# A change to a kernel

A Trainium2 kernel in raw Bass. Each change is traced through the code before it is run; then its result is given, and at the end why.

## The inputs

The reference program's inputs, by name, type and shape:

~~~text
L0_attn_x: float32 [2, 1024, 256]
L0_attn_W_in: float32 [1344, 256]
L0_attn_conv_w: float32 [768, 4]
L0_attn_dt_bias: float32 [64]
L0_attn_A_log: float32 [64]
L0_attn_D: float32 [64]
L0_attn_norm_w: float32 [512]
L0_attn_W_out: float32 [256, 512]
L0_ffn_w_gate: float32 [256, 8]
L0_ffn_w_gate_up: float32 [8, 256, 256]
L0_ffn_w_down: float32 [8, 128, 256]
L0_ffn_w_sh_gate_up: float32 [256, 1024]
L0_ffn_w_sh_down: float32 [512, 256]
L1_attn_w_qkv: float32 [768, 256]
L1_attn_b_qkv: float32 [768]
L1_attn_w_out: float32 [256, 256]
L1_attn_b_out: float32 [256]
L1_ffn_w1: float32 [1024, 256]
L1_ffn_b1: float32 [1024]
L1_ffn_w2: float32 [256, 1024]
L1_ffn_b2: float32 [256]
L2_attn_ln_scale: float32 [256]
L2_attn_ln_bias: float32 [256]
L2_attn_mix_k: float32 [256]
L2_attn_mix_v: float32 [256]
L2_attn_mix_r: float32 [256]
L2_attn_time_first: float32 [256]
L2_attn_time_decay: float32 [256]
L2_attn_Wk: float32 [256, 256]
L2_attn_Wv: float32 [256, 256]
L2_attn_Wr: float32 [256, 256]
L2_attn_Wo: float32 [256, 256]
L2_ffn_wq_gate: int32 [704, 256]
L2_ffn_s_gate: float32 [704]
L2_ffn_wq_up: int32 [704, 256]
L2_ffn_s_up: float32 [704]
L2_ffn_wq_down: int32 [256, 704]
L2_ffn_s_down: float32 [256]
L3_attn_ln1_g: float32 [256]
L3_attn_ln1_b: float32 [256]
L3_attn_ln2_g: float32 [256]
L3_attn_ln2_b: float32 [256]
L3_attn_tm_g: float32 [256]
L3_attn_tm_b: float32 [256]
L3_attn_time_decay: float32 [256]
L3_attn_time_first: float32 [256]
L3_attn_Wk: float32 [256, 256]
L3_attn_Wv: float32 [256, 256]
L3_attn_Wr: float32 [256, 256]
L3_attn_Wo: float32 [256, 256]
L3_attn_bo: float32 [256]
L3_attn_cm_g: float32 [256]
L3_attn_cm_b: float32 [256]
L3_attn_Wck: float32 [256, 1024]
L3_attn_Wcv: float32 [1024, 256]
L3_attn_Wcr: float32 [256, 256]
L3_ffn_router_weight: float32 [8, 256]
L3_ffn_router_bias: float32 [8]
L3_ffn_gate_up_proj: float32 [8, 256, 512]
L3_ffn_gate_up_proj_bias: float32 [8, 512]
L3_ffn_down_proj: float32 [8, 256, 256]
L3_ffn_down_proj_bias: float32 [8, 256]
~~~

## The kernel

This version passes the check below. Parts that the changes do not touch are left out, as marked.

~~~python
from contextlib import ExitStack
import concourse.bass as bass
from concourse import mybir
from concourse.alu_op_type import AluOpType as ALU
F32 = mybir.dt.float32
BF16 = mybir.dt.bfloat16
I32 = mybir.dt.int32
U32 = mybir.dt.uint32
ACT = mybir.ActivationFunctionType
AX = mybir.AxisListType
P = 128
BATCH, SEQ, DIM = 2, 1024, 256
TOKENS = BATCH * SEQ
TILES = TOKENS // P
GROUP = 512
GT = GROUP // P
HALVES = SEQ // GROUP
DK = DIM // P
HID, HEADS, HEAD_P, STATE, CONV_K = 512, 64, 8, 128, 4
CONV_BLK = (HID + 2 * STATE) // P
Z_BLK = HID // P
D_IN = 2 * HID + 2 * STATE + HEADS
N_EXP = 8
SHARED = 4
# ... lines 25 to 43 left out
Q_BLK = -(-QH // P)
# ... lines 45 to 48 left out
    def __init__(self, sem, per, credit=0, base=0):
        self.sem, self.per, self.credit, self.base = sem, per, credit, base
    def grant(self, eng):
        eng.sem_inc(self.sem, self.credit)
    def done(self, trip, n=None):
        n = self.per - 1 if n is None else n
        return self.base + self.credit + trip * self.per + n + 1
# ... lines 56 to 61 left out
    def wait_room(self, pe, trip, n):
        pe.wait_ge(self.freed.sem, self.freed.room(trip, n))
    def wait_filled(self, eng, trip, n):
        eng.wait_ge(self.filled.sem, self.filled.done(trip, n))
# ... lines 66 to 70 left out
def layer0(nc, mem, ctx, io):
    sb, ps, sem = mem.scoped(ctx, "l0")
    BLK = 32
# ... lines 74 to 79 stand in the diff
    w, moe = mem.l0, mem.moe
    before = sb("before", [P, 1, P])
    after = sb("after", [P, P])
# ... lines 83 to 87 left out
    xa = sb("xa", [P, TILES, DIM])
# ... lines 89 to 110 left out
    until = sb("until", [P, NB - 1, P])
# ... lines 112 to 125 left out
    owner = sb("owner", [P, MOE_TILES], I32)
# ... lines 127 to 131 left out
    fill = flat[:, 0:P].rearrange("p (e t) -> p e t", e=N_EXP)
# ... lines 133 to 137 left out
    tables = [wide[:, (8 + i) * P:(9 + i) * P] for i in range(8)]
    lg, rank, chosen, first = [t.rearrange("p (t e) -> p t e", e=N_EXP) for t in tables[0:4]]
# ... lines 140 to 147 stand in the diff
    hmT = [xa[:, 4, i * P:(i + 1) * P] for i in range(2)]
    oe = [xa[:, 14 + i, :] for i in range(2)]
# ... lines 150 to 163 stand in the diff
        names += [("in", g, j) for j in range(CONV_BLK + Z_BLK)]
        for u in range(SHARED):
            names += [("gate", g, u), ("up", g, u)]
            if u > 0:
                names += [("down", g, 2 * u - 2), ("down", g, 2 * u - 1)]
        for c in range(NCH):
            for k in range(PIECES):
                for f in steps_at.get((g, c, k), []):
                    names += tile_jobs(f)
                if c == 0 and k % 2 == 1:
                    names.append(("down", g, 2 * SHARED - 2 + k // 2))
                if (c, k) == (NCH - 1, 1) and g + 1 < GROUPS:
                    names += [("xT", g + 1, i) for i in range(DK)]
    order = [(n, 4 + i % 3) for i, n in enumerate(names)]
# ... lines 178 to 184 stand in the diff
            order += [(("near", g, c), 0), (("state", g, c), 1), (("far", g, c), 1), (("y", g, c), 2), (("tok", g, c), 3)]
            if (g % HALVES, c) != (HALVES - 1, NCH - 1):
                order.append((("next", g, c), 3))
    jobs = Jobs(mem, banks, 1, order)
# ... lines 189 to 195 left out
    pre_ready = Event(sem("l0_pre_ready"), CONV_BLK)
    z_ready = Event(sem("l0_z_ready"), Z_BLK)
    conv_ready = Event(sem("l0_conv_ready"), CONV_BLK)
    xbc_ready = Event(sem("l0_xbc_ready"), CONV_BLK)
    silu_ready = Event(sem("l0_silu_ready"), SHARED)
    hid_ready = Event(sem("l0_hid_ready"), SHARED, credit=2)
# ... lines 202 to 208 left out
    bc_landed = [sem(f"l0_bc_landed{k}") for k in range(PIECES)]
    dd_ready = Event(sem("l0_dd_ready"), NCH * PIECES)
# ... lines 211 to 215 left out
    e_ready = Event(sem("l0_e_ready"), NCH * PIECES)
    m_ready = Event(sem("l0_m_ready"), NCH * PIECES)
    strip_done = Event(sem("l0_strip_done"), NCH * PIECES, credit=PIECES)
# ... lines 219 to 233 left out
    xgT_ready = Event(moe.xgT_ready, MOE_TILES)
    s_ready = Event(moe.s_ready, MOE_TILES)
    h_ready = Event(moe.h_ready, MOE_TILES)
    hT_ready = Event(moe.hT_ready, MOE_TILES)
    oe_ready = Event(moe.oe_ready, MOE_TILES)
    added = Event(moe.added, TILES)
    slots_in, slots_out = mem.slots_in, mem.slots_out
    block = ctx.enter_context(nc.Block())
    @block.sync
    def _(sp):
# ... lines 244 to 249 left out
        sp.dma_start(mem.cols[:, :], io["cols"]).then_inc(mem.col_ready, 16)
        sp.dma_start(w.sh_gate_up, io["w_sh_gate_up"].rearrange("(k p) n -> p k n", p=P)).then_inc(w.ffn_sem, 16)
        sp.dma_start(w.down[:, 0:SHARED, :], io["w_sh_down"].rearrange("(e p) n -> p e n", p=P)).then_inc(w.ffn_sem, 16)
# ... lines 253 to 260 left out
        sp.dma_start(w.gate_up,
                     io["w_gate_up"].rearrange("(ek p) f -> p ek f", p=P)).then_inc(w.moe_sem, 16)
        sp.dma_start(w.down[:, SHARED:, :], io["w_down"].rearrange("(e p) n -> p e n", p=P)).then_inc(w.moe_sem, 16)
# ... lines 264 to 274 left out
        def tile_step(f):
# ... lines 276 to 279 left out
            if 0 <= i < MOE_TILES:
                sp.wait_ge(oe_ready.sem, oe_ready.done(0, i))
                sp.dma_start(slots_out[i * P:(i + 1) * P, :], oe[i % 2]).then_inc(moe.oe_out[i % 2], 16)
        for g in range(GROUPS):
# ... lines 284 to 287 left out
            sp.wait_ge(lc_out, 16 * PIECES * (g + 1))
# ... lines 289 to 293 left out
            for c in range(NCH):
                if (g, c) == places[0][0:2]:
                    sp.wait_ge(moe.scattered, 16 * TOP_K * TILES)
# ... lines 297 to 303 left out
        jobs.wait_filled(sp, 0, ("gu", MOE_TILES - 1))
        sp.dma_start(l1.w2, io["w2T"].rearrange("(k p) n -> p k n", p=P)).then_inc(l1.sem, 16)
        jobs.wait_filled(sp, 0, ("in", GROUPS - 1, CONV_BLK + Z_BLK - 1))
        sp.dma_start(l1.w1, io["w1T"].rearrange("(k p) n -> p k n", p=P)).then_inc(l1.sem, 16)
    @block.tensor
    def _(pe):
        def mm(out, lhsT, rhs, start=True, stop=True, **kw):
            return nc.tensor.matmul(out, lhsT, rhs, start=start, stop=stop, **kw)
# ... lines 312 to 327 left out
        def in_proj(g, j):
            c0 = HID + j * P if j < CONV_BLK else (j - CONV_BLK) * P
            jobs.wait_room(pe, 0, ("in", g, j))
            for k in range(DK):
                last = mm(jobs.bank(("in", g, j)), w.win[:, k, c0:c0 + P], xnT[:, k, :], k == 0, k == DK - 1)
            jobs.fill(last, ("in", g, j))
        def sums(g):
            a_all = a[:, g * GT:(g + 1) * GT, :].rearrange("p c h -> p (c h)")
            jobs.wait_room(pe, 0, ("sums", g))
            mm(jobs.bank(("sums", g))[:, 0:256], within[:, :, :].rearrange("p q i -> p (q i)"), a_all)
            jobs.fill(mm(jobs.bank(("sums", g))[:, 256:512], before[:, 0, :], a_all), ("sums", g))
            jobs.wait_room(pe, 0, ("since", g))
            mm(jobs.bank(("since", g))[:, 0:256], until[:, 0, :], a_all)
            jobs.fill(mm(jobs.bank(("since", g))[:, 256:512], until[:, 1, :], a_all), ("since", g))
            jobs.wait_room(pe, 0, ("until", g))
            mm(jobs.bank(("until", g))[:, 0:256], until[:, 2, :], a_all)
            jobs.fill(mm(jobs.bank(("until", g))[:, 256:512], after[:, :], a_all), ("until", g))
            jobs.wait_room(pe, 0, ("all", g))
            jobs.fill(mm(jobs.bank(("all", g))[:, 0:256], ones[:, 0:P], a_all), ("all", g))
        def unit(g, u):
            for i, half in ((0, "gate"), (1, "up")):
                jobs.wait_room(pe, 0, (half, g, u))
                for k in range(DK):
                    last = mm(jobs.bank((half, g, u)), w.gu(u, k, i), xnT[:, k, :], k == 0, k == DK - 1)
                jobs.fill(last, (half, g, u))
        def down(g, n):
            u, t0 = n // 2, 2 * (n % 2)
            jobs.wait_room(pe, 0, ("down", g, n))
            pe.wait_ge(hid_ready.sem, hid_ready.done(g, u))
            for i in range(2):
                last = mm(jobs.bank(("down", g, n))[:, DIM * i:DIM * (i + 1)],
# ... lines 359 to 388 stand in the diff
                for k in range(DK):
# ... lines 390 to 395 stand in the diff
                last = nc.tensor.transpose(jobs.bank(("tok", g, c))[:, k * P:(k + 1) * P],
                                           xbc[:, k, c * P:(c + 1) * P], ident[:, :])
            jobs.fill(last, ("tok", g, c))
        def b_and_cb(g, c):
# ... lines 400 to 402 left out
            nc.tensor.transpose(bank[:, 0:P], xbc[:, 4, tok], ident[:, :])
            mm(bank[:, P:2 * P], xbc[:, 4, tok], xbc[:, 5, tok])
            for q in range(NB):
                part = slice(c * P + q * BLK, c * P + (q + 1) * BLK)
# ... lines 407 to 423 left out
        def near(g, c, k):
            n = c * PIECES + k
            if k == 0:
                pe.wait_ge(xp_ready.sem, xp_ready.done(g, c))
                jobs.wait_room(pe, 0, ("near", g, c))
            pe.wait_ge(m_ready.sem, m_ready.done(g, n))
            bank = jobs.bank(("near", g, c))
            for i in range(PH):
                h = k * PH + i
                last = mm(bank[32 * (h % 4):32 * (h % 4) + 32, (h // 4) * BLK:(h // 4 + 1) * BLK],
                          xp[:, h, :], e[:, k, i, :], skip_group_check=True)
            last.then_inc(strip_done.sem, 1)
# ... lines 436 to 449 left out
        def out_proj(g, c):
            if (g, c) == (0, 0):
                pe.wait_ge(wn_ready.sem, 1)
            pe.wait_ge(yg_ready.sem, yg_ready.done(g, c))
            pe.wait_ge(ysq_ready.sem, ysq_ready.done(g, c))
            jobs.wait_room(pe, 0, ("out", g, c))
            bank = jobs.bank(("out", g, c))
            for k in range(Z_BLK):
                mm(bank[:, 256:257], ysq[:, k, :], ones[:, 0:1], k == 0, k == Z_BLK - 1)
            for k in range(Z_BLK):
                last = mm(bank[:, 0:DIM], yg[:, k, :], w.out[:, k, :], k == 0, k == Z_BLK - 1)
            jobs.fill(last, ("out", g, c))
# ... lines 462 to 468 left out
        for g in range(1, GROUPS):
            for j in blocks[g - 1]:
                in_proj(0, j)
            pe.wait_ge(xa_ready.sem, xa_ready.done(0, g))
            turn_rows("early", g, xa[:, g * GT:(g + 1) * GT, :])
            side(g, xnT2)
        in_proj(0, CONV_BLK + Z_BLK - 1)
# ... lines 476 to 478 left out
        mm(jobs.bank("counts")[:, 0:P], prior, every)
# ... lines 480 to 490 stand in the diff
                if u == SHARED - 1:
# ... lines 492 to 495 left out
                if u > 0:
                    down(g, 2 * u - 2)
                    down(g, 2 * u - 1)
            for c in range(NCH):
                from_before(g, c)
                for k in range(PIECES):
# ... lines 502 to 506 left out
                    if c == 0 and k % 2 == 1:
                        down(g, 2 * SHARED - 2 + k // 2)
                    if k == 2 and c + 1 < NCH:
                        b_and_cb(g, c + 1)
                    if k == 3 and c > 0:
                        out_proj(g, c - 1)
                    if (c, k) == (NCH - 1, 1) and g + 1 < GROUPS:
# ... lines 514 to 520 stand in the diff
            jobs.wait_filled(act, 0, (name, g, 1))
            nc.scalar.activation(dst[:, 1, :], jobs.bank((name, g, 1)), ACT.Copy).then_inc(xnT_act.sem, 1)
            jobs.free(act.drain(), (name, g, 1))
        def in_proj(g, j):
            jobs.wait_filled(act, 0, ("in", g, j))
            if j < CONV_BLK:
                if j == 0 and g > 0:
                    act.wait_ge(conv_ready.sem, conv_ready.done(g - 1))
                nc.scalar.activation(pre[:, j, CONV_K - 1:], jobs.bank(("in", g, j)), ACT.Copy).then_inc(
                    pre_ready.sem, 1)
            else:
                if j == CONV_BLK and g > 0:
                    act.wait_ge(yg_ready.sem, yg_ready.done(g - 1))
                nc.scalar.activation(zs[:, j - CONV_BLK, :], jobs.bank(("in", g, j)), ACT.Silu).then_inc(
                    z_ready.sem, 1)
            jobs.free(act.drain(), ("in", g, j))
        def block_sums(g):
            jobs.wait_filled(act, 0, ("all", g))
            jobs.wait_filled(act, 0, ("sums", g))
            bank = jobs.bank(("sums", g))
            nc.scalar.activation(lc[:, :, :].rearrange("p c h -> p (c h)"), bank[:, 0:256], ACT.Copy).then_inc(
# ... lines 542 to 544 left out
            jobs.free(act.drain(), ("sums", g))
            for i, part in enumerate(("since", "until")):
                jobs.wait_filled(act, 0, (part, g))
                last = nc.scalar.activation(decay[:, 2 * i:2 * i + 2, :, :].rearrange("p s c h -> p (s c h)"),
                                            jobs.bank((part, g)), ACT.Exp)
                jobs.free(act.drain(), (part, g))
# ... lines 551 to 553 left out
            jobs.free(act.drain(), ("all", g))
# ... lines 555 to 571 left out
        def exps(g, c, k):
            n = c * PIECES + k
            part = bc[:, k, :, :]
            act.wait_ge(dd_ready.sem, dd_ready.done(g, n))
            nc.scalar.activation(part, part, ACT.Relu, scale=-1.0)
            act.drain()
            act.wait_ge(strip_done.sem, strip_done.room(g, n))
# ... lines 579 to 584 stand in the diff
                if i >= 2:
                    act.wait_ge(h_ready.sem, h_ready.done(0, i - 2))
                nc.scalar.activation(tanh[:, i % 2, :], jobs.bank(("gu", i))[:, 0:P], ACT.Tanh, scale=0.5).then_inc(
                    s_ready.sem, 1)
            if 0 <= f - 3 < MOE_TILES:
                i = f - 3
                jobs.wait_filled(act, 0, ("dn", i))
                if i >= 2:
# ... lines 593 to 605 stand in the diff
        act.wait_ge(mem.l0_row_ready, 16)
        nc.scalar.activation(exp_a[:, :], row("A_log"), ACT.Exp).then_inc(expa_ready.sem, 1)
        turned("xT", 0, xnT)
        blocks = ((0, 1, 2), (3, 4, 5), (6, 7, 8))
        for g in range(1, GROUPS):
            for j in blocks[g - 1]:
                in_proj(0, j)
# ... lines 613 to 615 left out
        in_proj(0, CONV_BLK + Z_BLK - 1)
# ... lines 617 to 620 left out
        act.drain()
        nc.scalar.activation(a[:, :, :], a[:, :, :], ACT.Ln, bias=1.0).then_inc(soft_ready.sem, 1)
# ... lines 623 to 631 stand in the diff
                if u < SHARED - 1:
                    conv_silu(g, 2 * u)
                    conv_silu(g, 2 * u + 1)
            act.wait_ge(hid_ready.sem, hid_ready.done(g, SHARED - 1))
# ... lines 636 to 638 left out
            for k in range(PIECES):
                exps(g, 0, k)
            for c in range(NCH):
# ... lines 642 to 648 left out
                act.wait_ge(strip_done.sem, strip_done.done(g, (c + 1) * PIECES - 1))
# ... lines 650 to 652 left out
                nc.scalar.activation(yd[:, :, :].rearrange("p a i -> p (a i)"), jobs.bank(("near", g, c)),
                                     ACT.Copy).then_inc(yd_ready.sem, 1)
                jobs.free(act.drain(), ("near", g, c))
                for f in steps_at.get((g, c, PIECES - 1), []):
                    tile_step(f)
# ... lines 658 to 664 stand in the diff
        nc.gpsimd.memset(mem.lower[:, :, :], 1.0)
        nc.gpsimd.memset(mem.ones[:, :], 1.0)
        nc.gpsimd.memset(mem.ident[:, :], 0.0)
        pool.drain()
        nc.gpsimd.affine_select(out=mem.ident[:, :], in_=mem.ident[:, :], compare_op=ALU.not_equal, fill=1.0,
# ... lines 670 to 710 left out
        pool.wait_ge(mem.col_ready, 16)
# ... lines 712 to 744 left out
        def scatter(t):
            if t == 0:
                pool.wait_ge(moe.slots_ready, 1)
                pool.wait_ge(cleared, 16 * CLEARS)
            for i in range(TOP_K):
                nc.gpsimd.indirect_dma_start(slots_in, bass.IndirectOffsetOnAxis(slot_u[:, i, t:t + 1], 0),
                                             xa[:, t, :], None).then_inc(moe.scattered, 16)
        def fetch(t):
            if t == 0:
# ... lines 754 to 789 stand in the diff
    def _(dve):
        def down_add(g, n):
            t0 = g * GT + 2 * (n % 2)
            dve.drain()
            jobs.wait_filled(dve, 0, ("down", g, n))
            xt = x[:, t0:t0 + 2, :].rearrange("p t d -> p (t d)")
            jobs.free(nc.vector.tensor_tensor(xt, jobs.bank(("down", g, n)), xt, ALU.add), ("down", g, n))
        def out_stats(g, c):
            jobs.wait_filled(dve, 0, ("out", g, c))
            nc.vector.tensor_scalar(yr[:, 0:1], jobs.bank(("out", g, c))[:, 256:257], 1.0 / HID, 1e-5, ALU.mult,
                                    ALU.add).then_inc(ssq_ready.sem, 1)
        def out_add(g, c):
            dve.drain()
            dve.wait_ge(yr_ready.sem, yr_ready.done(g, c))
            xt = x[:, g * GT + c, :]
            jobs.free(nc.vector.scalar_tensor_tensor(out=xt, in0=jobs.bank(("out", g, c))[:, 0:DIM], scalar=yr[:, 1:2],
                                                     in1=xt, op0=ALU.mult, op1=ALU.add), ("out", g, c))
# ... lines 807 to 916 left out
        def conv(g, j):
            dve.wait_ge(pre_ready.sem, pre_ready.done(g, j))
            nc.vector.tensor_scalar(xbc[:, j, :], pre[:, j, 0:GROUP], col("conv_w", j * CONV_K), None, ALU.mult)
            for i in range(1, CONV_K):
                dve.drain()
                nc.vector.scalar_tensor_tensor(out=xbc[:, j, :], in0=pre[:, j, i:i + GROUP],
                                               scalar=col("conv_w", j * CONV_K + i), in1=xbc[:, j, :],
                                               op0=ALU.mult, op1=ALU.add)
            if g % HALVES == HALVES - 1:
                nc.vector.memset(pre[:, j, 0:CONV_K - 1], 0.0)
            else:
                nc.vector.tensor_copy(pre[:, j, 0:CONV_K - 1], pre[:, j, GROUP:])
            dve.drain().then_inc(conv_ready.sem, 1)
# ... lines 930 to 956 left out
        def near(g, c, k):
            n = c * PIECES + k
            dve.wait_ge(e_ready.sem, e_ready.done(g, n))
            nc.vector.tensor_tensor(e[:, k, :, :], e[:, k, :, :], spread(cbd[:, :], 1, PH),
                                    ALU.mult).then_inc(m_ready.sem, 1)
        def from_state(g, c):
            jobs.wait_filled(dve, 0, ("state", g, c))
# ... lines 964 to 969 stand in the diff
            if c == 0:
# ... lines 971 to 995 left out
        def tile_step(f):
            if 0 <= f - 1 < MOE_TILES:
                i = f - 1
                dve.wait_ge(s_ready.sem, s_ready.done(0, i))
                if i >= 2:
                    jobs.wait_filled(dve, 0, ("th", i - 2))
# ... lines 1002 to 1005 left out
                nc.vector.scalar_tensor_tensor(out=hm[i % 2], in0=hm[i % 2], scalar=0.5, in1=bank[:, P:2 * P],
                                               op0=ALU.mult, op1=ALU.mult).then_inc(h_ready.sem, 1)
                jobs.free(dve.drain(), ("gu", i))
            if 0 <= f - 2 < MOE_TILES:
                i = f - 2
                jobs.wait_filled(dve, 0, ("th", i))
                if i >= 2:
                    jobs.wait_filled(dve, 0, ("dn", i - 2))
# ... lines 1014 to 1023 stand in the diff
        jobs.grant(dve)
# ... lines 1025 to 1033 left out
        normalise(0, xa).then_inc(xa_ready.sem, 1)
# ... lines 1035 to 1037 left out
        turned("xT", 0, xnT)
        dve.wait_ge(mem.l0_row_ready, 16)
# ... lines 1040 to 1051 stand in the diff
        route()
        for q in range(NB):
            rows = slice(q * BLK, (q + 1) * BLK)
            nc.vector.tensor_copy(diag[rows, :], before[rows, 0, rows])
            nc.vector.tensor_copy(turn[:, q, :].rearrange("p (s e) -> p s e", s=4),
# ... lines 1057 to 1068 stand in the diff
                    down_add(g, 2 * u - 2)
                    down_add(g, 2 * u - 1)
                if u == SHARED - 2:
# ... lines 1072 to 1095 stand in the diff
                    take_xs(g, c + 1)
                elif g + 1 < GROUPS:
                    turned("xT", g + 1, xnT)
# ... lines 1099 to 1104 stand in the diff
                    if g == 0:
                        dve.wait_ge(moe.scattered, 16 * TOP_K * TILES)
                    else:
                        jobs.wait_filled(dve, 0, ("xT", g, DK - 1))
# ... lines 1109 to 1127 stand in the diff
        self.banks, self.place = banks, {}
        uses = {}
        for job, b in order:
            self.place[job] = (b, uses.get(b, 0))
            uses[b] = uses.get(b, 0) + 1
# ... lines 1133 to 1141 left out
    def bank(self, job):
        return self.banks[:, self.place[job][0], :]
    def wait_room(self, pe, trip, job):
        b, n = self.place[job]
        pe.wait_ge(self.freed[b].sem, self.freed[b].room(trip, n))
    def fill(self, last, job):
        last.then_inc(self.filled[self.place[job][0]].sem, 1)
    def wait_filled(self, eng, trip, job):
        b, n = self.place[job]
        eng.wait_ge(self.filled[b].sem, self.filled[b].done(trip, n))
    def free(self, last, job):
        last.then_inc(self.freed[self.place[job][0]].sem, 1)
HB_TILES = SEQ // P
FFN_BLK = 8
BIT_EPS = 1e-8
def layer1(nc, mem, ctx, io):
    sb, ps, sem = mem.scoped(ctx, "l1")
    x, ident, ones, col, row, w = mem.x, mem.ident, mem.ones, mem.col, mem.row, mem.l1
# ... lines 1160 to 1181 left out
    order = []
# ... lines 1183 to 1200 left out
    jobs = Jobs(mem, banks, BATCH, order)
# ... lines 1202 to 1209 left out
    h_ready = Event(sem("l1_h_ready"), FFN_BLK * HALVES)
# ... lines 1211 to 1225 left out
        def mm(out, lhsT, rhs, start=True, stop=True):
            return nc.tensor.matmul(out, lhsT, rhs, start=start, stop=stop)
# ... lines 1228 to 1322 left out
        for i, part in enumerate((w.w1, w.w2)):
# ... lines 1324 to 1385 left out
        for part in (w2.gate, w2.up):
# ... lines 1387 to 1503 left out
def layer2(nc, mem, ctx, io):
    sb, ps, sem = mem.scoped(ctx, "l2")
    x, ident, ones, col, row, w = mem.x, mem.ident, mem.ones, mem.col, mem.row, mem.l2
# ... lines 1507 to 1516 left out
    part = sb("part", [P, DK, GROUP])
# ... lines 1518 to 1546 left out
    jobs = Jobs(mem, banks, 1, [(n, i % 8) for i, n in enumerate(names)])
# ... lines 1548 to 1561 left out
    h_ready = Event(sem("l2_h_ready"), Q_BLK, credit=2)
# ... lines 1563 to 1569 left out
    def _(pe):
        def mm(out, lhsT, rhs, start=True, stop=True):
            return nc.tensor.matmul(out, lhsT, rhs, start=start, stop=stop)
# ... lines 1573 to 1595 left out
        def down(g):
# ... lines 1597 to 1699 left out
    def _(dve):
# ... lines 1701 to 1753 left out
        def add(name, g):
            if name == "down":
                dve.wait_ge(skip_added.sem, skip_added.done(g))
            for t in range(GT // 2):
                jobs.wait_filled(dve, 0, (name, g, t))
                xt = x[:, g * GT + 2 * t:g * GT + 2 * t + 2, :]
                last = nc.vector.tensor_tensor(xt, xt, jobs.bank((name, g, t)).rearrange(
                    "p (t d) -> p t d", t=2), ALU.add)
                jobs.free(last, (name, g, t))
            dve.drain()
# ... lines 1764 to 1803 left out
        def sums(g):
            dve.wait_ge(kvr_ready.sem, kvr_ready.done(g))
            dve.wait_ge(exp_ready.sem, exp_ready.done(g, 1))
            nc.vector.tensor_tensor(c2v[:, :, :], c2[:, :, :], vv[:, :, :], ALU.mult)
            for k in range(DK):
                nc.vector.tensor_tensor_scan(den[:, k, 1:], c1[:, k, :], c2[:, k, :], initial=den[:, k, 0:1],
                                             op0=ALU.mult, op1=ALU.add)
            dve.drain()
            for k in range(DK):
                nc.vector.tensor_tensor_scan(num[:, k, 1:], c1[:, k, :], c2v[:, k, :], initial=num[:, k, 0:1],
                                             op0=ALU.mult, op1=ALU.add)
            dve.drain()
# ... lines 1816 to 1886 left out
        last = groups - 1
# ... lines 1888 to 1896 left out
GROUPS = TOKENS // GROUP
TOP_K = 2
MOE_TILES = (TOP_K * TOKENS - N_EXP) // P + N_EXP
# ... lines 1900 to 1914 left out
def layer3(nc, mem, ctx, io, out):
    sb, ps, sem = mem.scoped(ctx, "l3")
    x, ident, ones, col, row, w = mem.x, mem.ident, mem.ones, mem.col, mem.row, mem.l3
# ... lines 1918 to 1953 left out
    owner = sb("owner", [P, MOE_TILES], I32)
# ... lines 1955 to 1957 left out
    xgT = [dead[:, 3, :].rearrange("p (k t) -> p k t", k=DK), w.spare[:, 0, :].rearrange("p (k t) -> p k t", k=DK)]
# ... lines 1959 to 1970 left out
    got = [flat[:, i, :] for i in range(4)] + [dead[:, i, :] for i in range(4)]
    PAIRS = len(got) // TOP_K
# ... lines 1973 to 2016 left out
    jobs = Jobs(mem, banks, 1, [(n, i % 8) for i, n in enumerate(names)])
# ... lines 2018 to 2033 left out
    owner_ready = sem("l3_owner_ready")
# ... lines 2035 to 2041 stand in the diff
    h_ready = Event(moe.h_ready, MOE_TILES, base=MOE_TILES)
    hT_ready = Event(moe.hT_ready, MOE_TILES, base=MOE_TILES)
    oe_ready = Event(moe.oe_ready, MOE_TILES, base=MOE_TILES)
    added = Event(moe.added, TILES, base=TILES)
# ... lines 2046 to 2054 left out
    def _(sp):
# ... lines 2056 to 2065 left out
        sp.wait_ge(moe.scattered, scattered_base + 16 * TOP_K * TILES)
        for i in range(3):
            load(i)
        for i in range(MOE_TILES + 2):
            if i + 3 < MOE_TILES:
                jobs.wait_filled(sp, 0, ("tx", i))
                load(i + 3)
            if i >= 2:
                n = i - 2
                sp.wait_ge(oe_ready.sem, oe_ready.done(0, n))
                sp.dma_start(mem.slots_out[n * P:(n + 1) * P, :], oe[n % 2]).then_inc(moe.oe_out[n % 2], 16)
        out_d = out.rearrange("(g t p) d -> g p t d", p=P, t=GT)
        for g in range(GROUPS):
            sp.wait_ge(added.sem, added.done(0, (g + 1) * GT - 1))
# ... lines 2080 to 2082 left out
    def _(pe):
        def mm(out, lhsT, rhs, start=True, stop=True):
            return nc.tensor.matmul(out, lhsT, rhs, start=start, stop=stop)
# ... lines 2086 to 2111 left out
        def tx(i):
            pe.wait_ge(moe.xg_landed[i % 3], xg_base + 16 * (i // 3 + 1))
            jobs.wait_room(pe, 0, ("tx", i))
            for k in range(DK):
                last = nc.tensor.transpose(jobs.bank(("tx", i))[:, k * P:(k + 1) * P], xg[i % 3][:, k * P:(k + 1) * P],
                                           ident[:, :])
            jobs.fill(last, ("tx", i))
        expert = {}
        def gu(i):
# ... lines 2121 to 2132 left out
        def th(i):
# ... lines 2134 to 2136 left out
                last = nc.tensor.transpose(jobs.bank(("th", i))[:, k * P:(k + 1) * P], u_[:, i % 2, k * P:(k + 1) * P],
                                           ident[:, :])
            jobs.fill(last, ("th", i))
        def dn(i):
# ... lines 2141 to 2221 left out
    def _(act):
# ... lines 2223 to 2250 left out
        def tx(i):
# ... lines 2252 to 2260 left out
        def th(i):
# ... lines 2262 to 2267 left out
        def dn(i):
# ... lines 2269 to 2271 left out
            nc.scalar.activation(oe[i % 2], jobs.bank(("dn", i))[:, 0:DIM], ACT.Copy).then_inc(oe_ready.sem, 1)
# ... lines 2273 to 2308 left out
    def _(pool):
# ... lines 2310 to 2332 left out
        def scatter(g):
            if g == 0:
                pool.wait_ge(moe.slots_ready, 2)
            for t in range(2 * g, 2 * g + 2):
                for i in range(TOP_K):
                    nc.gpsimd.indirect_dma_start(mem.slots_in, bass.IndirectOffsetOnAxis(slot_u[:, i, t:t + 1], 0),
                                                 xn[:, t, :], None).then_inc(moe.scattered, 16)
        def fetch(t):
            if t == 0:
                for i in range(2):
                    pool.wait_ge(moe.oe_out[i], oe_base[i] + 16 * ((MOE_TILES - i + 1) // 2))
                pool.wait_ge(h_ready.sem, h_ready.done(0))
            if t >= PAIRS:
                pool.wait_ge(added.sem, added.done(0, t - PAIRS))
            for i in range(TOP_K):
                nc.gpsimd.indirect_dma_start(got[TOP_K * (t % PAIRS) + i], None, mem.slots_out,
                                             bass.IndirectOffsetOnAxis(slot_u[:, i, t:t + 1], 0)).then_inc(
                    moe.fetched[t % PAIRS], 16)
# ... lines 2351 to 2356 left out
    def _(dve):
# ... lines 2358 to 2482 left out
        def gu(i):
# ... lines 2484 to 2589 left out
        def add(t):
            dve.wait_ge(moe.fetched[t % PAIRS], fetched_base + 16 * TOP_K * (t // PAIRS + 1))
            for i in range(TOP_K):
                last = nc.vector.scalar_tensor_tensor(out=x[:, t, :], in0=got[TOP_K * (t % PAIRS) + i],
                                                      scalar=share[:, i, t:t + 1], in1=x[:, t, :],
                                                      op0=ALU.mult, op1=ALU.add)
                if i + 1 < TOP_K:
                    dve.drain()
            last.then_inc(added.sem, 1)
# ... lines 2599 to 2611 left out
class Taker:
    def __init__(self, region):
        self.region, self.at = region, 0
    def __call__(self, blocks, width):
        part = self.region[:, self.at:self.at + blocks * width]
        self.at += blocks * width
        return part.rearrange("p (a b) -> p a b", a=blocks)
class Memory(Named):
# ... lines 2620 to 2627 left out
        def sem(name):
            return self.ctx.enter_context(nc.semaphore(name))
        return sb, ps, sem
    def after_l0(self):
        sb, _, sem = self.scoped(self.ctx, "mid")
# ... lines 2633 to 2639 left out
        w.down = take(Q_BLK, DIM)
        w.sem = sem("w_l2")
        w = self.l3 = Named()
        w.sem, w.loads = sem("w_l3"), 9
        take = Taker(self.region_a)
        w.gate_up = take(N_EXP * DK, 2 * I_BLK * P)
        w.down = take(N_EXP * I_BLK, DIM)
# ... lines 2647 to 2652 left out
    def load_l2(self, sp, io):
        w = self.l2
        sp.dma_start(self.rows[:, :], io["rows"].broadcast_to([P, N_ROWS])).then_inc(self.row_ready, 16)
        for part, name in ((w.gate, "wq_gateT"), (w.up, "wq_upT")):
            sp.dma_start(part.bitcast(I32), io[name].rearrange("(k p) n -> p k n", p=P)).then_inc(w.sem, 16)
        full = (Q_BLK - 1) * P
        down = w.down.bitcast(I32)
        sp.dma_start(down[:, 0:Q_BLK - 1, :], io["wq_downT"][0:full, :].rearrange("(k p) n -> p k n", p=P)).then_inc(
            w.sem, 16)
        sp.dma_start(down[0:QH - full, Q_BLK - 1, :], io["wq_downT"][full:QH, :]).then_inc(w.sem, 16)
        for part, name in ((w.k, "l2_Wk"), (w.v, "l2_Wv"), (w.r, "l2_Wr"), (w.o, "l2_Wo")):
            sp.dma_start(part, io[name].rearrange("(k p) n -> p k n", p=P)).then_inc(w.sem, 16)
    def load_l3a(self, sp, io):
        w = self.l3
        for part, name in ((w.gate_up, "l3_gate_up"), (w.down, "l3_down"), (w.router, "l3_router")):
            sp.dma_start(part, io[name].rearrange("(k p) n -> p k n", p=P)).then_inc(w.sem, 16)
    def load_l3b(self, sp, io):
        w = self.l3
        for part, name in ((w.v, "l3_Wv"), (w.r, "l3_Wr"), (w.o, "l3_Wo"), (w.cr, "l3_Wcr"), (w.ck, "l3_Wck"),
                           (w.cv, "l3_Wcv")):
            sp.dma_start(part, io[name].rearrange("(k p) n -> p k n", p=P)).then_inc(w.sem, 16)
# ... lines 2674 to 2682 left out
def start_up(mem):
    sb, _, sem = mem.scoped(mem.ctx, "all")
    mem.x = sb("x", [P, TILES, DIM])
    mem.ident = sb("ident", [P, P])
    mem.ones = sb("ones", [P, P])
    mem.neg_half = sb("neg_half", [P, TILES])
    mem.lower = sb("lower", [P, N_EXP, N_EXP])
    mem.cols = sb("cols", [P, N_COLS])
    mem.l0_rows = sb("l0_rows", [P, N_L0_ROWS])
    mem.x_ready, mem.col_ready = sem("x_ready"), sem("col_ready")
    mem.l0_row_ready, mem.row_ready = sem("l0_row_ready"), sem("row_ready")
    mem.moments_ready, mem.rstd_ready = sem("moments_ready"), sem("rstd_ready")
    mem.const_ready, mem.n_const = sem("const_ready"), 1
    mem.psum_filled = [sem(f"psum_filled{b}") for b in range(8)]
    mem.psum_freed = [sem(f"psum_freed{b}") for b in range(8)]
    mem.filled_base, mem.freed_base = [0] * 8, [0] * 8
    moe = mem.moe = Named()
    moe.slots_ready, moe.scattered = sem("moe_slots_ready"), sem("moe_scattered")
    moe.xg_landed = [sem(f"moe_xg_landed{i}") for i in range(3)]
# ... lines 2702 to 2708 stand in the diff
    mem.region_b = sb("region_b", [P, 6144])
# ... lines 2710 to 2712 left out
    w.gate_up = take(N_EXP * DK, 256)
    w.sh_gate_up = take(DK, 1024)
    w.down = take(L0_UNITS, DIM)
    w.out = take(Z_BLK, DIM)
# ... lines 2717 to 2720 left out
    mem.l0_e = take(4, 512).rearrange("p a (h i) -> p a h i", h=16)
    mem.l0_bc = take(4, 512).rearrange("p a (i h) -> p a i h", h=16)
# ... lines 2723 to 2725 left out
    l1.sem = sem("w_l1")
    w.in_sem, w.gate_sem, w.ffn_sem, w.out_sem = sem("w_in"), sem("w_gate"), sem("w_ffn"), sem("w_out")
    w.moe_sem = sem("w_moe")
    def gu(u, k, i):
# ... lines 2730 to 2733 left out
    w.gu = gu
def build(nc, io, out):
    with ExitStack() as whole:
        mem = Memory(nc, whole)
# ... lines 2738 to 2746 left out
def lay_out(v):
# ... lines 2748 to 2756 left out
    conv = v["L0_attn_conv_w"].reshape(CONV_BLK, P, CONV_K).transpose(1, 0, 2).reshape(P, -1)
# ... lines 2758 to 2775 left out
    gate_up = v["L3_ffn_gate_up_proj"]
# ... lines 2777 to 2795 left out
def kernel(**inputs):
# ... lines 2797 to 2805 left out
    got = run_bass_kernel_spmd(nc, [arrays], core_ids=[0])
    return got.results[0]["out"].reshape(BATCH, SEQ, DIM)
~~~

## The check

Each version is built for the chip and then run in the instruction-level simulator with its race detector on. The run must end, and the outputs must be finite and agree with the reference within bounds. A version can fail by a data race, a semaphore race, a deadlock, NaN or inf, wrong values, a read of memory that it has not written, or a refusal by the build. The simulator fills memory that was never written with NaN and refuses most reads of bytes that still belong to an earlier tile.

## Change 1, to the kernel above

~~~diff
--- before.py
+++ after.py
@@ -74,6 +74,7 @@
     NB = P // BLK
     PIECES, PH = 4, HEADS // 4
     NCH = GT
+    EARLY_CONVS = 5
     SIDE = HEADS + N_EXP
     x, ident, ones = mem.x, mem.ident, mem.ones
     col, row = mem.col, mem.l0_row
@@ -140,8 +141,8 @@
     prior = tables[4]
     count, upto, restart = [t.rearrange("p (e t) -> p e t", e=N_EXP) for t in tables[5:8]]
     xn = xa[:, 0:GT, :]
-    got = [xa[:, i, :] for i in range(8)]
-    PAIRS = len(got) // TOP_K
+    got = [xa[:, i, :] for i in range(TILES)]
+    got += [w.gate_up[:, N_EXP + i, :] for i in range(N_EXP)] + [w.down[:, SHARED + i, :] for i in range(N_EXP)]
     xg = [xa[:, 8 + i, :] for i in range(3)]
     xgT = [xa[:, 11 + i, :].rearrange("p (k t) -> p k t", k=DK) for i in range(2)]
     hm = [xa[:, 13, i * P:(i + 1) * P] for i in range(2)]
@@ -150,14 +151,14 @@
     lc_d = nc.dram_tensor("l0_lc_rows", (GROUPS, PIECES, GT, P * PH), F32).ap()
     banks = ps("l0_banks", [P, 8, GROUP])
     STEPS = MOE_TILES + 3
-    places = [(g, c, k) for g in range(GROUPS - 1) for c in range(NCH) for k in range(PIECES) if (g, c) >= (0, 2)]
-    places = sorted(places + [places[-1], places[-3]])
+    places = [(g, c, k) for g in range(GROUPS - 1) for c in range(NCH) for k in range(PIECES) if (g, c) >= (0, 3)]
+    places = sorted(places + [places[4 * i + 6] for i in range(STEPS - len(places))])
     assert len(places) == STEPS
     steps_at = {}
     for f, place in enumerate(places):
         steps_at.setdefault(place, []).append(f)
     def tile_jobs(f):
-        back = (("gu", f - 1), ("th", f - 2), ("dn", f - 3), ("tx", f))
+        back = (("tx", f), ("gu", f - 1), ("dn", f - 3), ("th", f - 2))
         return [(job, i) for job, i in back if 0 <= i < MOE_TILES]
     names = [("xT", 0, k) for k in range(DK)]
     for g in range(GROUPS):
@@ -178,7 +179,7 @@
     order += [(("early", g, k), k) for g in range(1, GROUPS) for k in range(DK)]
     order += [("counts", 2)] + [(("side", g), 7) for g in range(GROUPS)]
     for g in range(GROUPS):
-        order += [(("sums", g), 7), (("since", g), 3), (("until", g), 2), (("all", g), 1)]
+        order += [(("sums", g), 0), (("since", g), 3), (("until", g), 2), (("all", g), 1)]
         order += [(("bc", g, 0), 7), (("bc", g, 1), 7), (("bc", g, 2), 7), (("out", g, 0), 7), (("bc", g, 3), 7)]
         order += [(("out", g, c), 7) for c in range(1, NCH)]
         for c in range(NCH):
@@ -359,30 +360,10 @@
                           hT[:, u, (t0 + i) * P:(t0 + i + 1) * P], w.down[:, u, :])
             jobs.fill(last, ("down", g, n))
         expert = {}
+        def owner_of(i):
+            if i < MOE_TILES:
+                expert[i] = pe.value_load(owner[0:1, i:i + 1], min_val=0, max_val=N_EXP - 1)
         def tile_step(f):
-            if 0 <= f - 1 < MOE_TILES:
-                i = f - 1
-                if i == 0:
-                    pe.wait_ge(w.moe_sem, 32)
-                n = expert[i] = pe.value_load(owner[0:1, i:i + 1], min_val=0, max_val=N_EXP - 1)
-                jobs.wait_room(pe, 0, ("gu", i))
-                pe.wait_ge(xgT_ready.sem, xgT_ready.done(0, i))
-                for k in range(DK):
-                    part = w.gate_up[:, bass.ds(n * DK + k, 1), :]
-                    last = mm(jobs.bank(("gu", i))[:, 0:2 * P], xgT[i % 2][:, k, :], part.rearrange("p a n -> p (a n)"),
-                              k == 0, k == DK - 1)
-                jobs.fill(last, ("gu", i))
-            if 0 <= f - 2 < MOE_TILES:
-                i = f - 2
-                pe.wait_ge(h_ready.sem, h_ready.done(0, i))
-                jobs.wait_room(pe, 0, ("th", i))
-                jobs.fill(nc.tensor.transpose(jobs.bank(("th", i))[:, 0:P], hm[i % 2], ident[:, :]), ("th", i))
-            if 0 <= f - 3 < MOE_TILES:
-                i = f - 3
-                jobs.wait_room(pe, 0, ("dn", i))
-                pe.wait_ge(hT_ready.sem, hT_ready.done(0, i))
-                part = w.down[:, bass.ds(expert[i] + SHARED, 1), :]
-                jobs.fill(mm(jobs.bank(("dn", i))[:, 0:DIM], hmT[i % 2], part.rearrange("p a n -> p (a n)")), ("dn", i))
             if f < MOE_TILES:
                 pe.wait_ge(moe.xg_landed[f % 3], 16 * (f // 3 + 1))
                 jobs.wait_room(pe, 0, ("tx", f))
@@ -390,6 +371,31 @@
                     last = nc.tensor.transpose(jobs.bank(("tx", f))[:, k * P:(k + 1) * P],
                                                xg[f % 3][:, k * P:(k + 1) * P], ident[:, :])
                 jobs.fill(last, ("tx", f))
+                if f == 0:
+                    owner_of(0)
+            if 0 <= f - 1 < MOE_TILES:
+                i = f - 1
+                if i == 0:
+                    pe.wait_ge(w.moe_sem, 32)
+                jobs.wait_room(pe, 0, ("gu", i))
+                pe.wait_ge(xgT_ready.sem, xgT_ready.done(0, i))
+                for k in range(DK):
+                    part = w.gate_up[:, bass.ds(expert[i] * DK + k, 1), :]
+                    last = mm(jobs.bank(("gu", i))[:, 0:2 * P], xgT[i % 2][:, k, :], part.rearrange("p a n -> p (a n)"),
+                              k == 0, k == DK - 1)
+                jobs.fill(last, ("gu", i))
+                owner_of(i + 1)
+            if 0 <= f - 3 < MOE_TILES:
+                i = f - 3
+                jobs.wait_room(pe, 0, ("dn", i))
+                pe.wait_ge(hT_ready.sem, hT_ready.done(0, i))
+                part = w.down[:, bass.ds(expert[i] + SHARED, 1), :]
+                jobs.fill(mm(jobs.bank(("dn", i))[:, 0:DIM], hmT[i % 2], part.rearrange("p a n -> p (a n)")), ("dn", i))
+            if 0 <= f - 2 < MOE_TILES:
+                i = f - 2
+                pe.wait_ge(h_ready.sem, h_ready.done(0, i))
+                jobs.wait_room(pe, 0, ("th", i))
+                jobs.fill(nc.tensor.transpose(jobs.bank(("th", i))[:, 0:P], hm[i % 2], ident[:, :]), ("th", i))
         def by_tokens(g, c):
             jobs.wait_room(pe, 0, ("tok", g, c))
             for k in range(Z_BLK):
@@ -480,11 +486,14 @@
         jobs.fill(mm(jobs.bank("counts")[:, P:2 * P], ones[:, 0:P], every), "counts")
         pe.wait_ge(a_ready.sem, 1)
         for g in range(GROUPS):
-            sums(g)
             if g > 0:
                 pe.wait_ge(xnT_dve.sem, xnT_dve.done(0, GROUPS - 1 + g))
                 pe.wait_ge(xnT_act.sem, xnT_act.done(0, GROUPS - 1 + g))
-                for j in range(CONV_BLK + Z_BLK):
+                in_proj(g, 0)
+            sums(g)
+            if g > 0:
+                out_proj(g - 1, NCH - 1)
+                for j in range(1, CONV_BLK + Z_BLK):
                     in_proj(g, j)
             pe.wait_ge(w.ffn_sem, 16 * 2)
             for u in range(SHARED):
@@ -514,7 +523,7 @@
                         pe.wait_ge(xn_ready.sem, xn_ready.done(0, g))
                         turn_rows("xT", g + 1, xn)
                 assemble(g, c)
-            out_proj(g, NCH - 1)
+        out_proj(GROUPS - 1, NCH - 1)
     @block.scalar
     def _(act):
         def turned(name, g, dst):
@@ -579,6 +588,13 @@
             nc.scalar.activation(e[:, k, :, :], part.rearrange("p i h -> p h i"),
                                  ACT.Exp, scale=-1.0).then_inc(e_ready.sem, 1)
         def tile_step(f):
+            if f < MOE_TILES:
+                jobs.wait_filled(act, 0, ("tx", f))
+                if f >= 2:
+                    jobs.wait_filled(act, 0, ("gu", f - 2))
+                nc.scalar.activation(xgT[f % 2].rearrange("p k t -> p (k t)"), jobs.bank(("tx", f))[:, 0:DIM],
+                                     ACT.Copy).then_inc(xgT_ready.sem, 1)
+                jobs.free(act.drain(), ("tx", f))
             if 0 <= f - 1 < MOE_TILES:
                 i = f - 1
                 jobs.wait_filled(act, 0, ("gu", i))
@@ -593,13 +609,6 @@
                     act.wait_ge(moe.oe_out[i % 2], 16 * (i // 2))
                 nc.scalar.activation(oe[i % 2], jobs.bank(("dn", i))[:, 0:DIM], ACT.Copy).then_inc(oe_ready.sem, 1)
                 jobs.free(act.drain(), ("dn", i))
-            if f < MOE_TILES:
-                jobs.wait_filled(act, 0, ("tx", f))
-                if f >= 2:
-                    jobs.wait_filled(act, 0, ("gu", f - 2))
-                nc.scalar.activation(xgT[f % 2].rearrange("p k t -> p (k t)"), jobs.bank(("tx", f))[:, 0:DIM],
-                                     ACT.Copy).then_inc(xgT_ready.sem, 1)
-                jobs.free(act.drain(), ("tx", f))
         def square(g, c):
             act.wait_ge(yg_ready.sem, yg_ready.done(g, c))
             nc.scalar.activation(ysq[:, :, :], yg[:, :, :], ACT.Square).then_inc(ysq_ready.sem, 1)
@@ -623,9 +632,12 @@
         act.wait_ge(ranked.sem, 1)
         nc.scalar.activation(lg[:, :, :], lg[:, :, :], ACT.Exp).then_inc(lg_exp.sem, 1)
         for g in range(GROUPS):
+            if g > 0:
+                in_proj(g, 0)
+                square(g - 1, NCH - 1)
             block_sums(g)
             if g > 0:
-                for j in range(CONV_BLK + Z_BLK):
+                for j in range(1, CONV_BLK + Z_BLK):
                     in_proj(g, j)
             for u in range(SHARED):
                 gate(g, u)
@@ -658,7 +670,8 @@
                 if c + 1 < NCH:
                     place(g, c + 1)
                     exps(g, c + 1, PIECES - 1)
-                square(g, c)
+                    square(g, c)
+        square(GROUPS - 1, NCH - 1)
     @block.gpsimd
     def _(pool):
         nc.gpsimd.memset(mem.neg_half[:, :], -0.5)
@@ -754,36 +767,37 @@
                 for i in range(2):
                     pool.wait_ge(moe.oe_out[i], 16 * ((MOE_TILES - i + 1) // 2))
                 jobs.wait_filled(pool, 0, ("xT", GROUPS - 1, DK - 1))
-            if t >= PAIRS:
-                pool.wait_ge(added.sem, added.done(0, t - PAIRS))
             for i in range(TOP_K):
-                nc.gpsimd.indirect_dma_start(got[TOP_K * (t % PAIRS) + i], None, slots_out,
+                nc.gpsimd.indirect_dma_start(got[TOP_K * t + i], None, slots_out,
                                              bass.IndirectOffsetOnAxis(slot_u[:, i, t:t + 1], 0)).then_inc(
-                    moe.fetched[t % PAIRS], 16)
+                    moe.fetched[t], 16)
+        late = {0: ((8, 9), (10, 11)), 1: ((12, 13), (14, 15))}
         for g in range(GROUPS):
+            if g == 0:
+                for t in range(2 * GT):
+                    scatter(t)
             if g == GROUPS - 1:
                 for t in range(2 * GT):
                     fetch(t)
-            if g == 0:
-                for t in range(2 * GT):
-                    scatter(t)
             differences(g, 0)
+            if g == GROUPS - 1:
+                for t in range(2 * GT, 3 * GT):
+                    fetch(t)
             weigh(g, 0)
-            if g == 0:
-                for t in range(2 * GT, 3 * GT):
-                    scatter(t)
             for c in range(NCH):
+                ahead, behind = late.get(c, ((), ())) if g == 0 else ((), ())
                 if c + 1 < NCH:
                     differences(g, c + 1)
+                    for t in ahead:
+                        scatter(t)
                     weigh(g, c + 1)
                 if c > 0:
                     out_scale(g, c - 1)
                 gate(g, c)
-                if (g, c) == (0, 0):
-                    for t in range(3 * GT, 4 * GT):
-                        scatter(t)
+                for t in behind:
+                    scatter(t)
                 if g == GROUPS - 1:
-                    for t in range(2 * GT + 2 * c, 2 * GT + 2 * c + 2):
+                    for t in ((12, 13), (14,), (15,), ())[c]:
                         fetch(t)
             out_scale(g, NCH - 1)
     @block.vector
@@ -964,6 +978,7 @@
             nc.vector.tensor_tensor(by_head(yoff[:, :]), by_head(jobs.bank(("state", g, c))),
                                     spread(reach[:, 1, c, :], 2, HEAD_P), ALU.mult)
             jobs.free(dve.drain(), ("state", g, c))
+        def next_state(g, c):
             if (g % HALVES, c) == (HALVES - 1, NCH - 1):
                 nc.vector.memset(st[:, :], 0.0).then_inc(state_ready.sem, 1)
                 return
@@ -1014,10 +1029,10 @@
                 nc.vector.tensor_copy(hmT[i % 2], jobs.bank(("th", i))[:, 0:P]).then_inc(hT_ready.sem, 1)
                 jobs.free(dve.drain(), ("th", i))
         def add(t):
-            dve.wait_ge(moe.fetched[t % PAIRS], 16 * TOP_K * (t // PAIRS + 1))
+            dve.wait_ge(moe.fetched[t], 16 * TOP_K)
             for i in range(TOP_K):
                 dve.drain()
-                last = nc.vector.scalar_tensor_tensor(out=x[:, t, :], in0=got[TOP_K * (t % PAIRS) + i],
+                last = nc.vector.scalar_tensor_tensor(out=x[:, t, :], in0=got[TOP_K * t + i],
                                                       scalar=share[:, i, t:t + 1], in1=x[:, t, :],
                                                       op0=ALU.mult, op1=ALU.add)
             last.then_inc(added.sem, 1)
@@ -1040,12 +1055,15 @@
         for n in range(1, GROUPS):
             normalise(n, xa[:, n * GT:(n + 1) * GT, :]).then_inc(xa_ready.sem, 1)
         side(0)
+        dve.wait_ge(mem.col_ready, 16)
         for n in range(1, GROUPS):
             if n > 1:
                 jobs.wait_filled(dve, 0, ("side", n - 1))
             turned("early", n, xnT2)
             if n > 1:
                 side(n - 1)
+            for j in range(2 * n - 2, min(2 * n, EARLY_CONVS)):
+                conv(0, j)
         side(GROUPS - 1)
         dve.wait_ge(mem.const_ready, mem.n_const)
         dve.wait_ge(mask_ready.sem, 1)
@@ -1057,12 +1075,13 @@
                                   ident[:, :].rearrange("p (s r e) -> p s r e", s=4, r=NB)[:, :, q, :])
         step_sizes()
         dispatch()
-        dve.wait_ge(mem.col_ready, 16)
         for g in range(GROUPS):
-            for j in range(CONV_BLK):
+            for j in range(EARLY_CONVS if g == 0 else 0, CONV_BLK):
                 conv(g, j)
-                if g == GROUPS - 1:
-                    add(j)
+                if g > 0 and j == 0:
+                    out_stats(g - 1, NCH - 1)
+                if g > 0 and j == 1:
+                    out_add(g - 1, NCH - 1)
             for u in range(SHARED):
                 hidden(g, u)
                 if u > 0:
@@ -1072,24 +1091,29 @@
                     dve.wait_ge(xbc_ready.sem, xbc_ready.done(g))
                     take_xs(g, 0)
                     take_cb(g, 0)
-            if g == GROUPS - 1:
-                add(CONV_BLK)
-                add(CONV_BLK + 1)
             dve.wait_ge(decay_ready.sem, decay_ready.done(g, 0))
             for c in range(NCH):
-                near(g, c, 0)
-                if c > 0:
+                if c == 0:
+                    from_state(g, c)
+                    near(g, c, 0)
+                else:
+                    near(g, c, 0)
                     take_y(g, c - 1)
-                from_state(g, c)
+                    from_state(g, c)
+                next_state(g, c)
                 near(g, c, 1)
                 for f in steps_at.get((g, c, 0), []):
                     tile_step(f)
+                if g == GROUPS - 1:
+                    add(4 * c + 0)
                 if c > 1:
                     out_add(g, c - 2)
                 from_chunk(g, c)
                 near(g, c, 2)
                 for f in steps_at.get((g, c, 1), []):
                     tile_step(f)
+                if g == GROUPS - 1:
+                    add(4 * c + 1)
                 if c == 0:
                     down_add(g, 2 * SHARED - 2)
                 if c + 1 < NCH:
@@ -1099,6 +1123,8 @@
                 near(g, c, 3)
                 for f in steps_at.get((g, c, 2), []):
                     tile_step(f)
+                if g == GROUPS - 1:
+                    add(4 * c + 2)
                 if c + 1 < NCH:
                     take_cb(g, c + 1)
                 if c == NCH - 2 and g + 1 < GROUPS:
@@ -1109,19 +1135,16 @@
                     normalise(g + 1, xn).then_inc(xn_ready.sem, 1)
                 for f in steps_at.get((g, c, 3), []):
                     tile_step(f)
+                if g == GROUPS - 1:
+                    add(4 * c + 3)
                 if c == 0:
                     down_add(g, 2 * SHARED - 1)
                 if c > 0:
                     out_stats(g, c - 1)
-                if g == GROUPS - 1 and c > 0:
-                    add(2 * GT + 2 * c - 2)
-                    add(2 * GT + 2 * c - 1)
             take_y(g, NCH - 1)
             out_add(g, NCH - 2)
-            out_stats(g, NCH - 1)
-            out_add(g, NCH - 1)
-        add(TILES - 2)
-        add(TILES - 1)
+        out_stats(GROUPS - 1, NCH - 1)
+        out_add(GROUPS - 1, NCH - 1)
         dve.drain()
 class Jobs:
     def __init__(self, mem, banks, trips, order):
@@ -2035,7 +2058,7 @@
     bias_moved, bias_split = sem("l3_bias_moved"), sem("l3_bias_split")
     moe = mem.moe
     xg_base, oe_base = 16 * (MOE_TILES // 3), [16 * ((MOE_TILES - i + 1) // 2) for i in range(2)]
-    scattered_base, fetched_base = 16 * TOP_K * TILES, 16 * TOP_K * (TILES // PAIRS)
+    scattered_base, fetched_base = 16 * TOP_K * TILES, 16 * TOP_K
     xgT_ready = Event(moe.xgT_ready, MOE_TILES, base=MOE_TILES)
     g_ready = Event(sem("l3_g_ready"), MOE_TILES)
     s_ready = Event(moe.s_ready, MOE_TILES, base=MOE_TILES)
@@ -2702,7 +2725,7 @@
     moe.xgT_ready, moe.s_ready = sem("moe_xgT_ready"), sem("moe_s_ready")
     moe.h_ready, moe.hT_ready = sem("moe_h_ready"), sem("moe_hT_ready")
     moe.oe_ready, moe.oe_out = sem("moe_oe_ready"), [sem(f"moe_oe_out{i}") for i in range(2)]
-    moe.fetched, moe.added = [sem(f"moe_fetched{i}") for i in range(4)], sem("moe_added")
+    moe.fetched, moe.added = [sem(f"moe_fetched{t}") for t in range(TILES)], sem("moe_added")
     mem.slots_in = mem.nc.dram_tensor("slots_in", (MOE_TILES * P, DIM), F32).ap()
     mem.slots_out = mem.nc.dram_tensor("slots_out", (MOE_TILES * P, DIM), F32).ap()
     mem.region_a = sb("region_a", [P, 13088])
~~~

### Trace

1. The hunks, in order.
- `EARLY_CONVS = 5`: new constant.
- `got`: 32 buffers, namely `xa[:, 0..15]`, `w.gate_up[:, 8..15]`, `w.down[:, 4..11]`; layer 0's `PAIRS` is removed.
- `places` start at (0,3), with more doubled places; `tile_jobs` order becomes tx, gu, dn, th.
- `("sums", g)` moves from bank 7 to bank 0.
- PE `tile_step` is reordered; `owner_of` loads `owner` one step earlier.
- PE group loop: `in_proj(g,0)`, `sums(g)`, `out_proj(g-1,3)`, the rest.
- ACT `tile_step`: tx first. `square(g-1,3)` is deferred to the next group.
- Pool: `fetch` loses the wait on `added` and uses one semaphore per tile; scatters and fetches are rescheduled.
- DVE: `from_state` is split into `from_state` and `next_state`; `add` uses `moe.fetched[t]`; `conv(0,0..4)` move early with the `col_ready` wait; `out_stats`/`out_add(g-1,3)` are deferred; `add(4c+k)` sit in the last group.
- Layer 3 `fetched_base = 32`; 16 `moe.fetched` semaphores.

2. Counts. MOE_TILES = (4096−8)//128+8 = 39, STEPS = 42. Places: 4 for (0,3), plus 32, gives 36. Six extras have indices 6, 10, 14, 18, 22, 26, all below 36, so the assert holds. Index 6 is (1,0,2), and the last place stays (2,3,3). The wait `if (g, c) == places[0][0:2]` on SP follows to (0,3). Twelve more semaphores are taken; the total cannot be formed from the printed lines.

3. Bank order for banks 4–6. `names` comes from `tile_jobs`, and PE issues tx f, gu f−1, dn f−3, th f−2, the same order. A job waits for the one three places back in the rotation. tx f waits on gu f−2, freed by DVE in step f−1 after `s_ready`. gu f−1 waits on dn f−4, freed by ACT in step f−1. dn f−3 waits on th f−3, freed by DVE in step f−1. th f−2 waits on tx f, freed by ACT as the first part of step f. Does ACT's tx f need anything later on PE? It waits for tx f and `("gu", f-2)`, both issued before. Does DVE's step f block? It needs `s_ready(f-1)`, then th f−2, whose `h_ready(f-2)` DVE raised in step f−1. No cycle forms.

4. Bank 0 and bank 7. Bank 0 now holds early(1,0), early(2,0), early(3,0), sums 0, near(0,0..3), sums 1, and so on. PE's `sums(g)` waits for near(g−1,3) to be freed by ACT's copy into `yd`, which precedes ACT's `in_proj(g, 0)`. Bank 7 goes from side 3 straight to bc(0,0), and out(g−1,3) is now followed by bc(g,0). PE issues `out_proj(g-1,3)` before any `b_and_cb(g,·)`, matching the list.

5. Group boundary, g=1. PE: in(1,0), sums, since, until, all, out(0,3), in(1,1). ACT: in(1,0), square(0,3), block_sums(1), in(1,1). DVE: take_y(0,3), out_add(0,2), conv(1,0), out_stats(0,3), conv(1,1), out_add(0,3). ACT's in(1,0) waits on `conv_ready.done(0)`, met long before. `square(0,3)` waits on `yg_ready`, from Pool's `gate(0,3)`, fed by DVE's take_y(0,3), which comes before conv(1,0). `out_proj(0,3)` needs bank 7 freed by out_add(0,2), also earlier. Pool's `out_scale(0,3)` needs out_stats(0,3), which follows conv(1,0) and PE's out(0,3); neither depends on Pool's group 1. DVE then runs conv(1,1), needing PE in(1,1), issued right after out(0,3). The chain resolves. Does the deferred `out_add(0,3)` to x tile 3 collide? It is on DVE behind `dve.drain()`, like `down_add` and `add`.

6. Early convs. n=1 gives j=0,1; n=2 gives 2,3; n=3 gives 4. PE issues in(0,0..2) before early 1, and ACT copies them before its share of early 1, so `pre_ready.done(0,1)` arrives without DVE. conv(0,3) at n=2 needs block (3,4,5), issued before early 2. `col("conv_w", …)` is covered by the moved `dve.wait_ge(mem.col_ready, 16)`. `conv_ready` counts still rise in j order. Who zeroes `pre[:, j, 0:3]` before conv(0,0), and whether `xbc` aliases `wide` or `flat`, is in lines left out.

7. `owner_of(0)` runs after tx 0, which waits on `xg_landed[0]`; SP loads that after `moe.scattered`, whose scatters wait on `slots_ready`. The old load sat behind the same wait one step later. `owner_of(39)` is guarded by `i < MOE_TILES`.

8. Scatters: 0..7, then 8,9 | 10,11 at c=0 and 12,13 | 14,15 at c=1: 16 tiles × 2 × 16 = 512. DVE waits for 512 at c=2 of group 0 before overwriting `xn`; Pool's last scatter follows gate(0,1), which needs take_y(0,1) in DVE's c=2 start, ahead of that wait. Closed.

9. Fetch into `xa`. got[0..15] now cover xg (8–10), xgT (11,12), hm (13), oe (14,15), hmT (4). `fetch(0)` waits `oe_out[0] >= 320` and `oe_out[1] >= 304`, all 39 stores. Store 38 follows ACT's copy of dn 38, after PE's dn 38 and, since matmuls complete in order by the Trainium skill page "PSUM — Partial Sum Buffer", after every tx, gu and th. Stores read oe and are complete. `xn` is covered by `("xT", 3, 1)` filled.

10. Fetch into the weights. got[16..23] = `w.gate_up[:, 8..15]`, got[24..31] = `w.down[:, 4..11]`, each 256 wide; `down` has the 4 shared rows plus 8. PE's reads of both end with dn 38 at the latest, so step 9's wait covers them. The shared rows 0..3, still read in group 3, are untouched. One printed writer stands near: SP does `jobs.wait_filled(sp, 0, ("gu", MOE_TILES - 1))` and then loads `l1.w2`, which suggests that `l1.w2` lies over `gate_up`. Does it reach blocks 8..15? If so, that load and fetches 8..11 are unordered. The allocation (lines 2723–2725) is left out. With FFN_BLK = 8 and DIM = 256, w2 is 8×256 = 2048 elements, equal to blocks 0..7, and the offset `N_EXP + i` begins right after. The sizes fit a disjoint layout, unproven.

11. Adds against fetches in group 3. add(0..3) in c=0, 4..7 in c=1: fetched at Pool's start. add(8..11) in c=2: fetched after differences(3,0). add(12..15) in c=3: issued after gate(3,0), gate(3,1), gate(3,2). gate(3,2) needs take_y(3,2) at the start of DVE's c=3, before add(15). Each `fetched[t]` gets exactly 32, and the wait is for the full 32. `added` still rises 16 times. Layer 3 uses `fetched[0..3]`, each at 32 = `fetched_base`, replacing the old 128.

12. DVE neighbours. At c=0 `from_state` precedes `near(g,0,0)`: it needs PE's `from_before(g,0)`, issued before PE's near pieces, and `decay_ready`, waited just above. `next_state` follows after `from_state`'s drain or after `near`, which writes only `e`. The old `take_y` before `from_state` order holds for c>0. The final out_add(3,3) follows add(15) behind a drain.

13. Weighing. No certain fault is found. The riskiest new access is the gather into `w.gate_up[:, 8..15]` and `w.down[:, 4..11]`; its reads are closed by `pool.wait_ge(moe.oe_out[i], …)`, while the overlap with `l1.w2` and the early `conv` operands rest on omitted lines, where a data race would be the likeliest failure. The printed lines point to a pass.

Verdict before the run: it passes the check (chance of passing: 62 in 100).

### Result

The version deadlocked.

~~~text
DeadlockException: Deadlock detected!
simulate(): machine quiescent with 47 timeline(s) still parked — deadlock:
  core 0 I-122: parked on SemWait { wait: SyncWait { sync_type: semaphore, id: 173, ant_name: Some("l0_lc_ready"), wait_mode: sem_ge_imm, wait_value: Some(2), wait_reg: None }, receive_overhead_ns: 0 }
  core 0 I-1270: parked on SemWait { wait: SyncWait { sync_type: semaphore, id: 121, ant_name: Some("psum_freed6"), wait_mode: sem_ge_imm, wait_value: Some(15), wait_reg: None }, receive_overhead_ns: 29 }
  core 0 I-5281: parked on SemWait { wait: SyncWait { sync_type: semaphore, id: 107, ant_name: Some("psum_filled0"), wait_mode: sem_ge_imm, wait_value: Some(9), wait_reg: None }, receive_overhead_ns: 8 }
[cut]
~~~

## Trying a fix

The message is cut after three of 47 timelines. `psum_filled0` >= 9 is `("sums", 1)`: three `early`, `("sums", 0)`, four `near`, then itself. PE's printed `near` raises only `strip_done`, and ACT waits on that; likely no left-out line fills `near`. Bank 0 then holds five fills, and ACT parks in `block_sums(1)`. PE is past `sums(1)`: `psum_freed6` >= 15 is `in_proj(1, 4)`, waiting for ACT to free `("in", 1, 1)`. SP lacks the second `l0_lc_ready`. Moving `sums` to bank 0 set this off. It needs a bank whose jobs are all filled, listed in PE's order: bank 7, with `("sums", g + 1)` between `out(g, 2)` and `out(g, 3)`. The old list position would deadlock. Filling `near` could upset the later layers' `filled_base`.

~~~diff
--- before.py
+++ after.py
@@ -180,7 +180,12 @@
     order += [("counts", 2)] + [(("side", g), 7) for g in range(GROUPS)]
     for g in range(GROUPS):
-        order += [(("sums", g), 0), (("since", g), 3), (("until", g), 2), (("all", g), 1)]
+        if g == 0:
+            order.append((("sums", 0), 7))
+        order += [(("since", g), 3), (("until", g), 2), (("all", g), 1)]
         order += [(("bc", g, 0), 7), (("bc", g, 1), 7), (("bc", g, 2), 7), (("out", g, 0), 7), (("bc", g, 3), 7)]
-        order += [(("out", g, c), 7) for c in range(1, NCH)]
+        order += [(("out", g, c), 7) for c in range(1, NCH - 1)]
+        if g + 1 < GROUPS:
+            order.append((("sums", g + 1), 7))
+        order.append((("out", g, NCH - 1), 7))
         for c in range(NCH):
             order += [(("near", g, c), 0), (("state", g, c), 1), (("far", g, c), 1), (("y", g, c), 2), (("tok", g, c), 3)]
~~~

Every fill and free of bank 7 is counted, and the list now matches PE: `out(g, 2)`, `sums(g + 1)`, `out(g, 3)`, `bc(g + 1, 0)`. `out_proj(g, 3)` now waits for ACT to free `sums`, which follows `square(g, 3)` and should need nothing from that projection. Bank totals return to the kernel's own. Left-out waits in `block_sums`, and races of the gathers or `l1.w2`, hidden by the deadlock, remain the risk. Chance of passing: 77 in 100.

The patched version passed the check.

The pass bears out that the fills missing on bank 0 were the fault; the patched version was not run on a chip. The patch cures it and keeps PE's new order, but `("out", g, 3)` now needs ACT to free `("sums", g + 1)` first, an overlap given up. That no left-out line fills `near`, and that a fill there could upset `filled_base`, were guesses; filling `near` is another place to mend, untested.

## Why change 1 failed

A filled wait computed from a job's place on its bank counts right only if every earlier job in the same layer's list for that bank increments the bank's filled semaphore; `done` adds `n + 1` to the base. Before the change, `sums` sat on bank 7, and in layer 0 only `near` jobs followed the `early` jobs on bank 0, with ACT waiting for them on `strip_done`. A chip would hang too (not run), since the count is never reached.

The trace in hindsight. Step 4 went wrong. It listed bank 0 correctly, then checked one direction only: "PE's `sums(g)` waits for near(g−1,3) to be freed by ACT's copy". It never computed what `jobs.wait_filled(act, 0, ("sums", g))` asks for. In group 0 the count comes out right, 4 against 4, because no `near` job stands before `("sums", 0)`; the shortfall begins with group 1.

Step 5's "The chain resolves" is false: ACT stops in `block_sums(1)`, before it copies in(1,1). Step 13 inherited this.

Step 10's suspected overlap with `l1.w2` is not the reported fault. The patched version keeps the same `got`, and the simulator reported no race there, which settles nothing about the chip.

To carry over. When a job moves to another PSUM bank and its waits are computed from its place in that bank's list, check that every earlier job on the bank increments both the filled and the freed semaphore. Compare the wait value with the increments for the second group, not only the first.
